# A change to a kernel

A Trainium2 kernel in raw Bass. Each change is traced through the code before it is run; then its result is given, and at the end why.

## The inputs

From the reference program:

~~~python
kernel_name = 'mk_xattn_seq_d1_seqx_r4_0bd340'
~~~

The reference program's inputs, by name, type and shape:

~~~text
x: float32 [8, 112, 256]
ctx_1024: float32 [8, 375, 256]
L0_xattn_W_qkv: float32 [768, 256]
L0_xattn_b_qkv: float32 [768]
L0_xattn_W_o: float32 [256, 256]
L0_xattn_b_o: float32 [256]
L0_xattn_ln_gamma: float32 [256]
L0_xattn_ln_beta: float32 [256]
~~~

## The kernel

This version passes the check below. Parts that the changes do not touch are left out, as marked.

~~~python
from contextlib import ExitStack
import numpy as np
import concourse.bass as bass
from concourse import mybir
F32 = mybir.dt.float32
F32R = mybir.dt.float32r
ACT = mybir.ActivationFunctionType
ALU = mybir.AluOpType
AX_X = mybir.AxisListType.X
B, Q, KV, D, H, DK = 8, 112, 375, 256, 16, 16
EPS = 1e-5
PART = 128
EC = D // PART
NC = 3
KC = KV // NC
KVP = KV + 1
NP = H // 2
NG = H // 4
UNITS = NG * NC
GB = 4
VW = DK + 1
SIDES = 2 * DK
KROW = NP * KVP
Q_STACKS = ((0, 1), (1, 1 + GB), (1 + GB, B))
NQ = len(Q_STACKS)
HP = NP // 2
SPREAD = PART // SIDES
PRODUCTS = ((0, 0), (0, 1), (1, 0))
AHEAD = 3
# ... lines 30 to 39 stand in the diff
EARLY_HEADS = 14
# ... lines 41 to 47 stand in the diff
M1_JOBS = [("K", 0, 1), ("V", 0, 1), ("Q", 1, 1), ("K", 2, 1), ("MT", 0, 1), ("V", 2, 1), ("Q", 2, 1)]
for _i in range(B - AHEAD):
# ... lines 50 to 53 left out
    M0_JOBS.append(("K", _i + AHEAD, 0))
    M1_JOBS.append(("K", _i + AHEAD, 1))
# ... lines 56 to 58 left out
    M0_JOBS.append(("V", _i + AHEAD, 0))
    M1_JOBS.append(("V", _i + AHEAD, 1))
M0_JOBS += [("OT", 4), ("MT", 6), ("OT", 5), ("OT", 6), ("OT_HALF", 0), ("ONT_HALF", 0)]
# ... lines 62 to 68 stand in the diff
    _h = MAX_HEADS[-1].stop if MAX_HEADS else EARLY_HEADS
    _i, _u = divmod(_n, UNITS)
    MAX_HEADS.append(range(_h, min(B * H, _h + (FIRST_HEADS[_i] if _i < len(FIRST_HEADS) else HEADS)[_u])))
assert MAX_HEADS[-1].stop == B * H
def build(nc, x_nat, xT, ctxT, wT, woT, b_cols, bv_cols, b_o, gamma, beta, out):
    ctx = ExitStack()
    with ctx:
        def sb(name, shape, dt=F32):
            return ctx.enter_context(nc.sbuf_tensor(name, shape, dt))
# ... lines 78 to 80 left out
        w_raw = pw[:, 0:EC * 3 * D].rearrange("p (e n) -> p e n", e=EC)
        p_tile = pw[:, :].rearrange("p (r j q) -> p r j q", r=PR, j=4)
        w_hl = [sb(f"w_hl{s}", [PART, EC, 3 * D], F32R) for s in range(2)]
        wo = sb("wo", [PART, EC, D])
        x_space = sb("x_space", [PART, B * D])
        x_raw = x_space[:, 0:EC * B * Q].rearrange("p (e n) -> p e n", e=EC)
        xb = x_space[0:Q, :].rearrange("q (b d) -> q b d", b=B)
        k_stack = [sb(f"k_stack{i}", [PART, NP, KVP], F32R) for i in range(3)]
# ... lines 89 to 102 stand in the diff
        bv = sb("bv", [PART, EC])
        bo_rows = sb("bo_rows", [Q, D])
        g_rows = sb("g_rows", [Q, D])
        be_rows = sb("be_rows", [Q, D])
# ... lines 107 to 116 stand in the diff
        z = [sb(f"z{i}", [Q, D]) for i in range(2)]
        stats = sb("stats", [Q, 6])
        mv = [sb(f"mv{i}", [Q, 2]) for i in range(2)]
        var_eps = sb("var_eps", [Q, 1])
        minus_half = sb("minus_half", [Q, 1])
        rstd = sb("rstd", [Q, 1])
        yo = [sb(f"yo{i}", [Q, D]) for i in range(2)]
# ... lines 124 to 126 left out
        mx_bank = [bank(f"mx_bank{i}") for i in range(MR)]
        pv_bank = bank("pv_bank")
# ... lines 129 to 133 left out
        q_in = [[sem(f"q_in{k}_{side}") for side in range(2)] for k in range(NQ)]
        k_in = [[sem(f"k_in{i}_{t}") for t in range(2)] for i in range(3)]
        shift_in = [sem(f"shift_in{i}") for i in range(2)]
        half_in = [sem(f"half_in{t}") for t in range(2)]
        stored = [sem(f"stored{i}") for i in range(2)]
        w_hi, w_lo, wv_lo, x_hi, x_lo = sem("w_hi"), sem("w_lo"), sem("wv_lo"), sem("x_hi"), sem("x_lo")
# ... lines 140 to 143 left out
        q_clear = [sem(f"q_clear{k}") for k in range(NQ)]
        v_ones, bv_ready = sem("v_ones"), sem("bv_ready")
        m_full = [sem(f"m_full{i}") for i in range(len(JOBS))]
        q_hi, q_lo, k_hi, k_lo = sem("q_hi"), sem("q_lo"), sem("k_hi"), sem("k_lo")
        k_taken = sem("k_taken")
        v_ready = sem("v_ready")
        max_full, max_read = sem("max_full"), sem("max_read")
        neg_hi, neg_ready, shift_ready = sem("neg_hi"), sem("neg_ready"), sem("shift_ready")
        st_full, exp_done, pv_done = sem("st_full"), sem("exp_done"), sem("pv_done")
# ... lines 153 to 157 left out
        half_taken, half_norm, half_normT = sem("half_taken"), sem("half_norm"), sem("half_normT")
        last_scaled, last_ready = sem("last_scaled"), sem("last_ready")
        rstd_ready, y_ready, y_scaled, yo_ready = sem("rstd_ready"), sem("y_ready"), sem("y_scaled"), sem("yo_ready")
        W_ORDER = (1, 0, 2)
# ... lines 162 to 173 stand in the diff
        def q_stack_of(b):
            return [b0 <= b < b1 for b0, b1 in Q_STACKS].index(True)
        def m_job(*job):
            m = [job in jobs for jobs in JOBS].index(True)
            return m, JOBS[m].index(job)
        last_read = {
            "Q": lambda k, t: (q_lo, 2 * k + t + 1),
            "K": lambda b, t: (k_lo, 2 * b + t + 1) if b < AHEAD else (k_taken, 2 * (b - AHEAD) + t + 1),
# ... lines 182 to 191 left out
        def wait_full(eng, *job):
            m, n = m_job(*job)
            eng.wait_ge(m_full[m], n + 1)
            return m_bank[m]
        def q_pair(a):
            return 2 * (a % HP) + a // HP
        def q_parts(k):
            return q_first if k == 0 else q_hl
        def q_width(k):
# ... lines 201 to 228 stand in the diff
            wsrc = wT.rearrange("(e p) n -> p e n", p=PART)
            xsrc = xT.rearrange("(e p) n -> p e n", p=PART)
            csrc = ctxT.rearrange("(e p) b n -> p e b n", p=PART)
            def load_x(k):
                sp.dma_start(x_raw[:, :, q_rows(k)], xsrc[:, :, q_rows(k)]).then_inc(x_in[k], 16)
            def load_context(b):
                if b >= 2:
                    sp.wait_ge(c_lo, b - 1)
                sp.dma_start(c_raw[b % 2][:, :, 0:KV], csrc[:, :, b, :]).then_inc(c_in[b % 2], 16)
            def load_w(k):
                sp.dma_start(w_raw[:, :, k * D:(k + 1) * D], wsrc[:, :, k * D:(k + 1) * D]).then_inc(w_in[k], 16)
# ... lines 240 to 247 left out
            def stack_k(b, t):
                sp.wait_ge(k_hi, 2 * b + t + 1)
                sp.wait_ge(k_lo, 2 * b + t + 1)
                if b >= 3:
                    sp.wait_ge(st_full, UNITS * (b - 3) + UNITS // 2 * (t + 1))
                else:
                    sp.wait_ge(k_ones[b], 1)
                for slot, part in enumerate((0, 1, 0)):
                    last = SPREAD * (SIDES - 1) + slot
                    sp.dma_start(
                        k_stack[b % 3][slot:last + 1:SPREAD, HP * t:HP * (t + 1), :].rearrange("r a n -> r (a n)")
                        .bitcast(F32),
                        k_hl[b % 2][:, part, t, :].bitcast(F32)).then_inc(k_in[b % 3][t], 16)
            def store(b):
                if b < B - 1:
                    sp.wait_ge(yo_ready, b + 1)
                else:
# ... lines 265 to 278 stand in the diff
                    stack_k(i + AHEAD - 1, 1)
# ... lines 280 to 286 stand in the diff
                    stack_k(i + AHEAD, 0)
            for b in range(3, B):
                store(b)
            for i in range(2):
                sp.wait_ge(stored[i], 16 * (B // 2))
        @block.gpsimd
        def _(pool):
            nc.gpsimd.memset(q_stack[0][:].bitcast(F32), 0.0).then_inc(q_clear[0], 1)
            nc.gpsimd.memset(k_stack[0][:].bitcast(F32), 1.0).then_inc(k_ones[0], 1)
            nc.gpsimd.memset(k_stack[1][:].bitcast(F32), 1.0).then_inc(k_ones[1], 1)
            at = slice(2 * D, 3 * D)
            pool.wait_ge(w_hi, W_ORDER.index(2) + 1)
            nc.gpsimd.tensor_tensor(w_hl[1][:, :, at], w_raw[:, :, at], w_hl[0][:, :, at].bitcast(F32),
                                    op=ALU.subtract).then_inc(wv_lo, 1)
            nc.gpsimd.memset(ident[:, :], 0.0).then_inc(ident_clear, 1)
            pool.wait_ge(ident_clear, 1)
# ... lines 303 to 310 stand in the diff
                                        c_hl[b % 2][:, 0, :, :].bitcast(F32), op=ALU.subtract).then_inc(c_lo, 1)
# ... lines 312 to 322 stand in the diff
                pool.dma_start(tile[:], source.partition_broadcast(Q)).then_inc(const_in, 16)
            pool.wait_ge(x_lo, 3)
# ... lines 325 to 332 stand in the diff
                                        op=ALU.subtract).then_inc(k_lo, 1)
            def bias_into_x():
# ... lines 335 to 348 left out
            def scale_rows(b):
# ... lines 350 to 356 left out
                                        op=ALU.mult).then_inc(y_scaled, 1)
                pool.wait_ge(y_scaled, b + 1)
# ... lines 359 to 371 stand in the diff
                    for t in range(2):
                        subtract_k(i + AHEAD, t)
# ... lines 374 to 378 left out
        def _(act):
            wsrc = wT.rearrange("(e p) n -> p e n", p=PART)
            def load_w(k):
                act.dma_start(w_raw[:, :, k * D:(k + 1) * D], wsrc[:, :, k * D:(k + 1) * D]).then_inc(w_in[k], 16)
            load_w(1)
# ... lines 384 to 390 stand in the diff
            def context_hi(b):
                act.wait_ge(c_in[b % 2], 16 * (b // 2 + 1))
# ... lines 393 to 395 left out
                    wait_full(act, "V", b - 2, 1)
                nc.scalar.copy(c_hl[b % 2][:, 0, :, :], c_raw[b % 2][:, :, :]).then_inc(c_hi, 1)
# ... lines 398 to 404 stand in the diff
                                     ACT.Identity,
                                     bias=bqk[:, t:t + 1]).then_inc(q_hi, 1)
            def k_hi_part(b, t):
                src = wait_full(act, "K", b, t)
                if b >= 2:
                    act.wait_ge(k_in[(b - 2) % 3][t], 48 * ((b - 2) // 3 + 1))
                nc.scalar.activation(k_hl[b % 2][:, 0, t, :], src[:, 0:KVP], ACT.Identity,
                                     bias=bqk[:, 2 + t:3 + t]).then_inc(k_hi, 1)
            def take_k(b, t):
                src = wait_full(act, "K", b, t)
                if b > AHEAD:
                    act.wait_ge(k_lo, 2 * (b - 1) + t + 1)
                nc.scalar.activation(k_full[:, t, :], src[:, 0:KVP], ACT.Identity,
                                     bias=bqk[:, 2 + t:3 + t]).then_inc(k_taken, 1)
            def v_part(b, n):
                src = wait_full(act, "V", b, n)
                if b >= VR:
# ... lines 422 to 430 stand in the diff
            x_hi_part(0)
            w_hi_part(0)
# ... lines 433 to 439 left out
            for n in range(2):
                v_part(0, n)
# ... lines 442 to 446 left out
                q_hi_part(1, t)
            v_part(1, 0)
# ... lines 449 to 463 stand in the diff
            context_hi(3)
            for t in range(2):
# ... lines 466 to 468 left out
            def take_o(b):
                act.wait_ge(pv_done, NG * (b + 1))
# ... lines 471 to 473 left out
                nc.scalar.copy(o_raw[b % 2][:, :], pv_bank[:, 0:NG * Q]).then_inc(o_raw_ready, 1)
            def take_half(k):
                b = B - 1
# ... lines 477 to 488 stand in the diff
            def take_o_norm_t(b, *job):
                src = wait_full(act, *job)
                if job[0] == "MT":
                    act.wait_ge(shift_ready, job[1] + 2)
                nc.scalar.copy(o_normT[b % 2][:, :, :],
                               src[:, 0:EC * Q].rearrange("p (k q) -> p k q", k=EC)).then_inc(o_normT_ready, 1)
            for i in range(B):
                for u in range(UNITS):
# ... lines 497 to 503 stand in the diff
                        ACT.Exp, scale=float(DK) ** -0.5).then_inc(exp_done, 1)
                    if u == 1 and i == 0:
                        stack_shift_half(1)
                    if u in (2, 3) and i == 0:
                        v_part(2, u - 2)
                    if u in (4, 5) and i == 0:
# ... lines 510 to 520 stand in the diff
                            take_o_norm_t(NORM_WITH[i + 1], "MT", i + 1)
                    if u == 5 and i == 5:
                        take_o_norm_t(3, "ONT", 3)
                    if u == 8 and i == B - 1:
# ... lines 525 to 533 stand in the diff
        @block.vector
        def _(dve):
            for i in range(2):
# ... lines 537 to 545 stand in the diff
                at = slice(k * D, (k + 1) * D)
                nc.vector.tensor_tensor(w_hl[1][:, :, at], w_raw[:, :, at], w_hl[0][:, :, at].bitcast(F32),
                                        op=ALU.subtract).then_inc(w_lo, 1)
            def context_lo(b):
                dve.wait_ge(c_hi, b + 1)
                nc.vector.tensor_tensor(c_hl[b % 2][:, 1, :, :], c_raw[b % 2][:, :, :],
                                        c_hl[b % 2][:, 0, :, :].bitcast(F32), op=ALU.subtract).then_inc(c_lo, 1)
            def q_lo_part(k, t):
                m, _ = m_job("Q", k, t)
                dve.wait_ge(q_hi, 2 * k + t + 1)
                n = Q_STACKS[k][1] - Q_STACKS[k][0]
                nc.vector.scalar_tensor_tensor(
# ... lines 558 to 560 left out
                    op0=ALU.add, op1=ALU.subtract).then_inc(q_lo, 1)
# ... lines 562 to 567 left out
            def round_k(b, t):
                dve.wait_ge(k_taken, 2 * (b - AHEAD) + t + 1)
                dve.wait_ge(k_in[(b - 2) % 3][t], 48 * ((b - 2) // 3 + 1))
                nc.vector.tensor_copy(k_hl[b % 2][:, 0, t, :], k_full[:, t, :]).then_inc(k_hi, 1)
            def bias_rows():
                src = wait_full(dve, "BIAS")
                dve.wait_ge(const_in, 48)
                nc.vector.tensor_tensor(bo_rows[:, :], src[0:Q, 0:D], bo_rows[:, :], op=ALU.add).then_inc(bias_ready, 1)
# ... lines 576 to 585 left out
            for i in range(1, VR):
                nc.vector.memset(v_sb[i][:, :, :, DK:VW], 1.0).then_inc(v_ones, 1)
# ... lines 588 to 590 left out
            def head_max(n):
                b, h = n // H, n % H
                dve.wait_ge(max_full, n + 1)
                nc.vector.tensor_reduce(mx[b % 2][:, h % 2, q_pair(h // 2):q_pair(h // 2) + 1], mx_bank[n % MR][0:Q, 0:KV],
                                        axis=AX_X, op=ALU.max, negate=True).then_inc(max_read, 1)
            def negate_half(t):
                dve.wait_ge(max_read, H // 2 * (t + 1))
                src = mx[0][:, :, t:NP:2]
                hi = neg_half[t][:, :, 0, :]
                nc.vector.tensor_tensor(hi, src, src, op=ALU.max).then_inc(neg_hi, 1)
                dve.wait_ge(neg_hi, t + 1)
# ... lines 602 to 619 stand in the diff
            def normalise(b):
                src = wait_full(dve, "OT", b)[0:Q, :].rearrange("p (h c) -> p h c", h=H)
                nc.vector.reciprocal(rden[:, :, :], src[:, :, DK:VW]).then_inc(rden_ready, 1)
                dve.wait_ge(rden_ready, b + 1)
                nc.vector.tensor_tensor(o_norm[b % 2][:, :, :], src[:, :, 0:DK],
                                        rden[:, :, :].to_broadcast([Q, H, DK]), op=ALU.mult
                                        ).then_inc(o_norm_ready, 1)
            def layer_norm(b):
                src = wait_full(dve, "OUT", b)
# ... lines 629 to 631 left out
                nc.vector.tensor_tensor(z[b % 2][:, :], src[0:Q, D:2 * D], xb[:, b, :], op=ALU.add).then_inc(z_ready, 1)
# ... lines 633 to 636 left out
            def take_bv():
                dve.wait_ge(bv_in, 32)
                for e in range(EC):
                    last = nc.vector.tensor_copy(bv_rows[:, e, :], bv[:, e:e + 1].to_broadcast([PART, Q]))
                last.then_inc(bv_ready, 1)
# ... lines 642 to 651 left out
            for i in range(B):
                for u in range(UNITS):
                    heads = MAX_HEADS[UNITS * i + u]
# ... lines 655 to 664 left out
                    if u == X1 and i == 1:
                        bias_rows()
                    if u == X1 and 3 <= i <= 5:
# ... lines 668 to 676 stand in the diff
                        normalise(i - 1)
# ... lines 678 to 681 left out
                    if u == X2 and i == 5:
# ... lines 683 to 685 left out
                    if u == 5 and i == B - 2:
                        nc.vector.memset(mx_bank[2][:, :], 0.0).then_inc(pv_clear, 1)
# ... lines 688 to 691 left out
            def normalise_half(k):
                src = wait_full(dve, "OT_HALF", k)[0:Q, 0:H // 2 * PART // 4].rearrange("p (h c) -> p h c", h=H // 2)
                at = slice(H // 2 * k, H // 2 * (k + 1))
                nc.vector.reciprocal(rden[:, at, :], src[:, :, DK:VW]).then_inc(rden_ready, 1)
# ... lines 696 to 703 left out
            last = wait_full(dve, "OUT", b)[0:Q, D:2 * D]
            nc.vector.bn_stats(stats[:, :], last).then_inc(stats_ready, 1)
# ... lines 706 to 720 left out
        def _(pe):
# ... lines 722 to 728 left out
            def project(dst, lhs, rhs, hi, rhs_lo, lhs_lo):
                for k, ((a, c), parts) in enumerate(zip(PRODUCTS, (hi, (rhs_lo,), (lhs_lo,)))):
                    for semaphore, count in parts:
                        pe.wait_ge(semaphore, count)
                    for e in range(EC):
                        last = nc.tensor.matmul(dst, lhs(a, e), rhs(c, e), start=(k + e == 0),
                                                stop=(k == len(PRODUCTS) - 1 and e == EC - 1))
                return last
            def w_split(k):
                return W_ORDER.index(k) + 1
# ... lines 739 to 745 stand in the diff
                project(dst[:, 0:KVP], lambda a, e: w_hl[a][:, e, D + t * PART:D + (t + 1) * PART],
                        lambda a, e: c_hl[b % 2][:, a, e, :],
                        ((c_hi, b + 1), (w_hi, w_split(1))), (c_lo, b + 1), (w_lo, w_split(1))).then_inc(full, 1)
            def v_project(b, c):
# ... lines 750 to 752 left out
                last = project(m_bank[m][0:KC, (c % 2) * D:(c % 2 + 1) * D],
                               lambda a, e: c_hl[b % 2][:, a, e, c * KC:(c + 1) * KC],
                               lambda a, e: w_hl[a][:, e, 2 * D:3 * D],
                               ((c_hi, b + 1), (w_hi, w_split(2))), (wv_lo, 1), (c_lo, b + 1))
                if c != 0:
                    last.then_inc(m_full[m], 1)
            def scores_for_max(n):
                b, h = n // H, n % H
# ... lines 761 to 778 stand in the diff
                nc.tensor.transpose(dst[0:2 * NP, 0:Q], neg_half[t][:, :, :, :].rearrange("q s l a -> q (s l a)").bitcast(F32),
                                    ident[0:Q, 0:Q]).then_inc(full, 1)
            def transpose_max(b):
                dst, full = claim("MT", b)
# ... lines 783 to 795 stand in the diff
                    if n >= 2:
                        pe.wait_ge(exp_done, n - 1)
                elif n < WIDE + len(wide_ring):
# ... lines 799 to 834 stand in the diff
                for g in range(NG):
                    last = nc.tensor.transpose(dst[0:Q, g * PART:(g + 1) * PART],
                                               o_raw[b % 2][:, g * Q:(g + 1) * Q], ident[:, :])
                last.then_inc(full, 1)
            def norm_columns(dst, b):
                pe.wait_ge(o_norm_ready, b + 1)
                flat = o_norm[b % 2][:, :, :].rearrange("q h d -> q (h d)")
                for k in range(EC):
                    last = nc.tensor.transpose(dst[:, k * Q:(k + 1) * Q], flat[:, k * PART:(k + 1) * PART],
                                               ident[0:Q, 0:Q])
                return last
            def transpose_o_norm(b):
                dst, full = claim("ONT", b)
                norm_columns(dst, b).then_inc(full, 1)
            def out_project(b):
                dst, full = claim("OUT", b)
                pe.wait_ge(o_normT_ready, b + 1)
                for k in range(EC):
                    last = nc.tensor.matmul(dst[0:Q, D:2 * D], o_normT[b % 2][:, k, :], wo[:, k, :],
                                            start=(k == 0), stop=(k == EC - 1))
# ... lines 855 to 861 stand in the diff
                                               ident[:, :])
                last.then_inc(full, 1)
            def residual():
                dst, _ = claim("OUT", B - 1)
                pe.wait_ge(max_read, B * H)
                pe.wait_ge(xb_ready, B)
                nc.tensor.matmul(dst[0:Q, D:2 * D], ident[0:Q, 0:Q], xb[:, B - 1, :], start=True, stop=False)
            def transpose_norm_half(k):
                dst, full = claim("ONT_HALF", k)
                pe.wait_ge(half_norm, k + 1)
                flat = o_norm[(B - 1) % 2][:, :, :].rearrange("q h d -> q (h d)")
                nc.tensor.transpose(dst[:, 0:Q], flat[:, k * PART:(k + 1) * PART], ident[0:Q, 0:Q]).then_inc(full, 1)
            def out_half(k):
                pe.wait_ge(half_normT, k + 1)
                m, _ = m_job("OUT", B - 1)
                last = nc.tensor.matmul(m_bank[m][0:Q, D:2 * D], o_normT[(B - 1) % 2][:, k, :], wo[:, k, :],
                                        start=False, stop=(k == 1))
                if k == 1:
                    last.then_inc(m_full[m], 1)
            def bias_of_values():
                pe.wait_ge(bv_ready, 1)
                dst, full = claim("BIAS")
                for e in range(EC):
                    last = nc.tensor.matmul(dst[0:Q, 0:D], bv_rows[:, e, :], wo[:, e, :], start=(e == 0),
                                            stop=(e == EC - 1))
                last.then_inc(full, 1)
# ... lines 888 to 900 left out
            for n in range(EARLY_HEADS):
                scores_for_max(n)
                if n in EARLY_JOBS:
                    kind, *at = EARLY_JOBS[n]
                    if n == 9:
                        pe.wait_ge(ident_ready, 1)
                    projects[kind](*at)
            pe.wait_ge(v_ready, 4)
            pe.wait_ge(pv_clear, 1)
            for i in range(B):
# ... lines 911 to 919 stand in the diff
                    if u == X1 and i == 1:
                        bias_of_values()
                    if u == X1 and 3 <= i <= 5:
                        out_project(i - 3)
                    if u == X2 and 1 <= i <= 4:
# ... lines 925 to 939 left out
                    if u == UNITS - 1 and i == B - 1:
# ... lines 941 to 957 stand in the diff
            out_half(1)
def by_stack(a):
    rest = a.shape[1:]
    return a.reshape(2, 4, 2, DK, *rest).transpose(0, 2, 3, 1, *range(4, 4 + len(rest))).reshape(D, *rest)
# ... lines 962 to 987 left out
~~~

## The check

Each version is built for the chip and then run in the instruction-level simulator with its race detector on. The run must end, and the outputs must be finite and agree with the reference within bounds. A version can fail by a data race, a semaphore race, a deadlock, NaN or inf, wrong values, a read of memory that it has not written, or a refusal by the build. The simulator fills memory that was never written with NaN and refuses most reads of bytes that still belong to an earlier tile. The race detector takes semaphore waits and drains, with what follows from them, as order. Queue order serves between TensorE's matmuls and transposes, except in the row-tile case below; on another engine it does not order a compute instruction's write after an earlier compute instruction's read, whatever the distance. It also counts as data races, when nothing orders them, two engines on one PSUM bank and 32-partition quadrant, reads included; two matmuls from different row tiles of one tiling mode into one bank and quadrant; and two Pool instructions in which different Q7 cores both read or both write the same 16 partitions, the cores being counted from each operand's start partition. A wait on an engine's compute instruction covers its earlier compute instructions. Most reads of SBUF or PSUM bytes last written under another tensor's name are refused, padding included.

## Change 1, to the kernel above

~~~diff
--- before.py
+++ after.py
@@ -30,10 +30,11 @@
 VR = AHEAD + 1
 PR = 3 * NC
 MR = 3
-X1, X2, U_K = 1, 7, 3
-V_UNITS = ((11, 11, 11), (10, 11, 11), (9, 10, 11))
+Q1_SPLIT = 5
+X1, X2 = 1, 7
+U_K = (3, 5)
+U_V = ((11, 11, 11), (10, 11, 11), (9, 10, 11))
 HALF = UNITS // 2
-V_SLOT = (0, 2, 1)
 NORM_WITH = {3: 0, 4: 1, 5: 2, 6: 4, 7: 5}
 U_MT = (11, 9, X2, X2, X2, X2, 6)
 U_NEGATE = (10, 8, 6, 6, 6, 6, 5)
@@ -41,7 +42,7 @@
 EARLY_JOBS = {1: ("Q", 1, 0), 3: ("Q", 1, 1), 5: ("V", 1, 0), 7: ("V", 1, 1), 9: ("MT", 0, 0), 10: ("V", 1, 2),
               11: ("K", 2, 0), 13: ("K", 2, 1)}
 FIRST_JOBS = {1: (("MT", 0, 1), ("V", 2, 0)), 2: (("V", 2, 1),), 3: (("V", 2, 2),), 4: (("Q", 2, 0),), 5: (("Q", 2, 1),)}
-FIRST_K = 6
+FIRST_K = (6, 8)
 S0_JOBS = [("Q", 0, 0), ("K", 1, 0), ("V", 1, 0), ("MT", 0, 0)]
 S1_JOBS = [("Q", 0, 1), ("K", 1, 1), ("V", 1, 1)]
 M0_JOBS = [("K", 0, 0), ("V", 0, 0), ("Q", 1, 0), ("K", 2, 0), ("V", 2, 0), ("Q", 2, 0)]
@@ -62,7 +63,7 @@
 M1_JOBS += [("OUT", 2), ("ONT", 3), ("OUT", 3), ("OUT", 4), ("MT", 7), ("OUT", 5), ("ONT", 6), ("OUT", 6), ("OT_HALF", 1),
             ("ONT_HALF", 1)]
 JOBS = (M0_JOBS, M1_JOBS, S0_JOBS, S1_JOBS, [("OUT", B - 1)])
-HEADS = (1, 1, 3, 1, 1, 1, 1, 1, 3, 1, 1, 1)
+HEADS = (1, 1, 2, 1, 1, 1, 2, 1, 3, 1, 1, 1)
 FIRST_HEADS = ((2, 1, 2, 2, 2, 2, 2, 2, 2, 1, 1, 1), (2, 2, 2, 2, 2, 1, 2, 1, 2, 2, 2, 2))
 MAX_HEADS = []
 for _n in range(B * UNITS):
@@ -89,14 +90,12 @@
         c_raw = [sb(f"c_raw{i}", [PART, EC, KVP]) for i in range(2)]
         c_hl = [sb(f"c_hl{i}", [PART, 2, EC, KVP], F32R) for i in range(2)]
         k_hl = [sb(f"k_hl{i}", [PART, 2, 2, KVP], F32R) for i in range(2)]
+        k_full = sb("k_full", [PART, 2, KVP])
         q_first = sb("q_first", [PART, 2, 2, 1, Q], F32R)
         q_hl = sb("q_hl", [PART, 2, 2, GB, Q], F32R)
-        q_stack = [sb("q_stack0", [PART, 2, NP, 1, Q], F32R)] + [sb(f"q_stack{k}", [PART, NP, b1 - b0, Q], F32R)
-                                                                 for k, (b0, b1) in enumerate(Q_STACKS) if k > 0]
-        x_hl_last = sb("x_hl_last", [PART, 2, EC, Q_STACKS[2][1] * Q - Q_STACKS[2][0] * Q], F32R)
-        x_hl_early = (q_stack[2][:, :, :, :].rearrange("p a b q -> p (a b q)")[:, 0:2 * EC * Q_STACKS[2][0] * Q]
-                      .rearrange("p (s e n) -> p s e n", s=2, e=EC))
-        k_full = sb("k_full", [PART, 2, KVP])
+        q_stack = [sb(f"q_stack{k}", [PART, 2, NP, b1 - b0, Q], F32R) for k, (b0, b1) in enumerate(Q_STACKS)]
+        x_hl = (q_stack[2][:, :, :, :, :].rearrange("p s a b q -> p (s a b q)")[:, 0:2 * EC * B * Q]
+                .rearrange("p (s e n) -> p s e n", s=2, e=EC))
         v_sb = [sb(f"v_sb{i}", [PART, NC, H, VW]) for i in range(VR)]
         ident = sb("ident", [PART, PART])
         bqk = sb("bqk", [PART, 4])
@@ -107,10 +106,10 @@
         mx = [sb(f"mx{i}", [Q, 2, NP]) for i in range(2)]
         neg_m = [sb(f"neg_m{i}", [Q, 2, 2, NP], F32R) for i in range(2)]
         shift = [sb(f"shift{i}", [2 * 2 * NP, Q], F32R) for i in range(2)]
-        neg_half = [sb(f"neg_half{t}", [Q, 2, 2, HP], F32R) for t in range(2)]
-        shift_half = sb("shift_half", [2 * NP, Q], F32R)
         o_raw = [sb(f"o_raw{i}", [PART, NG * Q]) for i in range(2)]
         bv_rows = o_raw[1][:, 0:EC * Q].rearrange("p (e q) -> p e q", e=EC)
+        neg_half = [sb(f"neg_half{t}", [Q, 2, 2, HP], F32R) for t in range(2)]
+        shift_half = [sb(f"shift_half{t}", [2 * NP, Q], F32R) for t in range(2)]
         rden = sb("rden", [Q, H, 1])
         o_norm = [sb(f"o_norm{i}", [Q, H, DK]) for i in range(2)]
         o_normT = [sb(f"o_normT{i}", [PART, EC, Q]) for i in range(2)]
@@ -162,12 +161,7 @@
         WIDE = UNITS * (B - 2) + HALF
         wide_ring = st_bank + mx_bank[0:1]
         def pv_of(b, g):
-            return mx_bank[2] if b == B - 1 and g == NG // 2 else pv_bank
-        def unit_of(b, half, c, side):
-            return UNITS * b + HALF * half + 2 * c + 1 - side
-        def x_hl(k):
-            return (x_hl_last[:, :, :, :] if k == 2 else
-                    x_hl_early[:, :, :, Q_STACKS[k][0] * Q:Q_STACKS[k][1] * Q])
+            return pv_bank if b < B - 1 or g < NG // 2 else mx_bank[2]
         def st_of(n):
             return st_bank[n % 2] if n < WIDE else wide_ring[(n - WIDE) % len(wide_ring)]
         WARM = 4
@@ -201,28 +195,19 @@
             return (Q_STACKS[k][1] - Q_STACKS[k][0]) * Q
         def q_rows(k):
             return slice(Q_STACKS[k][0] * Q, Q_STACKS[k][1] * Q)
-        def stack_first_q(queue, side):
-            queue.wait_ge(q_hi, 2)
-            queue.wait_ge(q_lo, 2)
-            queue.wait_ge(q_clear[0], 1)
+        def stack_q(queue, k, side):
+            n = Q_STACKS[k][1] - Q_STACKS[k][0]
+            queue.wait_ge(q_hi, 2 * k + 2)
+            queue.wait_ge(q_lo, 2 * k + 2)
+            queue.wait_ge(q_clear[k], 2 if k == 1 else 1)
             for slot, part in enumerate((0, 0, 1)):
                 first = SPREAD * DK * side + slot
-                to = q_stack[0][first:first + SPREAD * (DK - 1) + 1:SPREAD, side, :, :, :]
+                to = q_stack[k][first:first + SPREAD * (DK - 1) + 1:SPREAD, side, :, :, :]
                 at = 64 * side
                 queue.dma_start(
                     to.rearrange("d a b q -> d a (b q)").bitcast(F32),
-                    q_first[at:at + 64, part, :, :, :].rearrange("r t b q -> r t (b q)").bitcast(F32)
-                ).then_inc(q_in[0][side], 16)
-        def stack_q(queue, k):
-            n = Q_STACKS[k][1] - Q_STACKS[k][0]
-            queue.wait_ge(q_hi, 2 * k + 2)
-            queue.wait_ge(q_lo, 2 * k + 2)
-            queue.wait_ge(q_clear[k], 1)
-            for slot, part in enumerate((0, 0, 1)):
-                to = q_stack[k][slot:slot + SPREAD * (SIDES - 1) + 1:SPREAD, :, :, :]
-                queue.dma_start(
-                    to.rearrange("d a b q -> d a (b q)").bitcast(F32),
-                    q_hl[:, part, :, 0:n, :].rearrange("r t b q -> r t (b q)").bitcast(F32)).then_inc(q_in[k][0], 16)
+                    q_parts(k)[at:at + 64, part, :, 0:n, :].rearrange("r t b q -> r t (b q)").bitcast(F32)
+                ).then_inc(q_in[k][side], 16)
         block = ctx.enter_context(nc.Block())
         @block.sync
         def _(sp):
@@ -265,14 +250,15 @@
                     sp.wait_ge(last_ready, 1)
                 sp.dma_start(out[b], yo[b % 2][:, :]).then_inc(stored[b % 2], 16)
             stack_k(0, 0)
-            stack_first_q(sp, 0)
+            stack_q(sp, 0, 0)
             stack_k(0, 1)
             load_context(3)
             for t in range(2):
                 stack_k(1, t)
-            stack_q(sp, 1)
-            stack_k(2, 0)
-            stack_k(2, 1)
+            for side in range(2):
+                stack_q(sp, 1, side)
+            for t in range(2):
+                stack_k(2, t)
             load_context(4)
             for i in range(B):
                 if i >= 1 and i + AHEAD - 1 < B:
@@ -280,7 +266,8 @@
                 if i + AHEAD + 2 < B:
                     load_context(i + AHEAD + 2)
                 if i == 1:
-                    stack_q(sp, 2)
+                    for side in range(2):
+                        stack_q(sp, 2, side)
                 if 3 <= i <= 5:
                     store(i - 3)
                 if i + AHEAD < B:
@@ -303,8 +290,9 @@
             nc.gpsimd.affine_select(out=ident[:, :], in_=ident[:, :], compare_op=ALU.not_equal, fill=1.0,
                                     base=0, pattern=[[-1, PART]], channel_multiplier=1).then_inc(ident_ready, 1)
             nc.gpsimd.memset(minus_half[:, :], -0.5).then_inc(half_ready, 1)
-            stack_first_q(pool, 1)
-            nc.gpsimd.memset(q_stack[1][:, :, :, :].bitcast(F32), 0.0).then_inc(q_clear[1], 1)
+            stack_q(pool, 0, 1)
+            nc.gpsimd.memset(q_stack[1][:, 0, Q1_SPLIT:NP, :, :].bitcast(F32), 0.0)
+            nc.gpsimd.memset(q_stack[1][:, 1, :, :, :].bitcast(F32), 0.0).then_inc(q_clear[1], 1)
             def context_lo(b):
                 pool.wait_ge(c_hi, b + 1)
                 nc.gpsimd.tensor_tensor(c_hl[b % 2][:, 1, :, :], c_raw[b % 2][:, :, :],
@@ -312,11 +300,12 @@
             pool.wait_ge(c_lo, 2)
             context_lo(2)
             nc.gpsimd.memset(k_stack[2][:].bitcast(F32), 1.0).then_inc(k_ones[2], 1)
-            context_lo(3)
             pool.wait_ge(x_lo, 2)
             pool.wait_ge(x_hi, 3)
-            nc.gpsimd.tensor_tensor(x_hl(2)[:, 1, :, :], x_raw[:, :, q_rows(2)], x_hl(2)[:, 0, :, :].bitcast(F32),
+            at = q_rows(2)
+            nc.gpsimd.tensor_tensor(x_hl[:, 1, :, at], x_raw[:, :, at], x_hl[:, 0, :, at].bitcast(F32),
                                     op=ALU.subtract).then_inc(x_lo, 1)
+            context_lo(3)
             for tile, source in ((bv, bv_cols), (wo, woT.rearrange("(e p) n -> p e n", p=PART))):
                 pool.dma_start(tile[:], source).then_inc(bv_in, 16)
             for tile, source in ((bo_rows, b_o), (g_rows, gamma), (be_rows, beta)):
@@ -325,8 +314,11 @@
             pool.dma_start(xb[:, :, :], x_nat.rearrange("b q d -> q b d")).then_inc(xb_in, 16)
             def clear_q():
                 for t in range(2):
-                    wait_full(pool, "Q", 1, t)
-                nc.gpsimd.memset(q_stack[2][:, :, :, :].bitcast(F32), 0.0).then_inc(q_clear[2], 1)
+                    wait_full(pool, "Q", 2, t)
+                for side in range(2):
+                    for a in range(NP):
+                        last = nc.gpsimd.memset(q_stack[2][:, side, a, :, :].bitcast(F32), 0.0)
+                last.then_inc(q_clear[2], 1)
             def subtract_k(b, t):
                 pool.wait_ge(k_hi, 2 * b + t + 1)
                 nc.gpsimd.tensor_tensor(k_hl[b % 2][:, 1, t, :], k_full[:, t, :], k_hl[b % 2][:, 0, t, :].bitcast(F32),
@@ -359,13 +351,13 @@
                 nc.gpsimd.tensor_tensor(yo[b % 2][:, :], yo[b % 2][:, :], be_rows[:, :],
                                         op=ALU.add).then_inc(yo_ready, 1)
             for i in range(B):
-                if i == 0:
-                    clear_q()
                 if 3 <= i <= 5:
                     inverse_deviation(i - 3)
                     scale_rows(i - 3)
                 if i + AHEAD + 1 < B:
                     context_lo(i + AHEAD + 1)
+                if i == 0:
+                    clear_q()
                 if i == 1:
                     bias_into_x()
                 if i + AHEAD < B:
@@ -384,7 +376,7 @@
             act.dma_start(bqk[:, :], b_cols).then_inc(bqk_in, 16)
             def x_hi_part(k):
                 act.wait_ge(x_in[k], 16)
-                nc.scalar.copy(x_hl(k)[:, 0, :, :], x_raw[:, :, q_rows(k)]).then_inc(x_hi, 1)
+                nc.scalar.copy(x_hl[:, 0, :, q_rows(k)], x_raw[:, :, q_rows(k)]).then_inc(x_hi, 1)
             def w_hi_part(k):
                 act.wait_ge(w_in[k], 16)
                 nc.scalar.copy(w_hl[0][:, :, k * D:(k + 1) * D], w_raw[:, :, k * D:(k + 1) * D]).then_inc(w_hi, 1)
@@ -398,7 +390,8 @@
             def q_hi_part(k, t):
                 src = wait_full(act, "Q", k, t)
                 if k == 2:
-                    act.wait_ge(q_in[1][0], 48)
+                    for side in range(2):
+                        act.wait_ge(q_in[1][side], 48)
                 n = Q_STACKS[k][1] - Q_STACKS[k][0]
                 nc.scalar.activation(q_parts(k)[:, 0, t, 0:n, :],
                                      src[:, 0:q_width(k)].rearrange("p (b q) -> p b q", b=n),
@@ -422,9 +415,9 @@
                     act.wait_ge(pv_done, NG * (b - VR + 1))
                 else:
                     act.wait_ge(v_ones, b + 1)
-                chunks = NC - 1 if n == 0 else 1
-                to = v_sb[b % VR][0:KC, n:NC:2, :, 0:DK]
-                nc.scalar.copy(to, src[0:KC, 0:chunks * D].rearrange("p (c h d) -> p c h d", c=chunks, h=H)
+                c0, chunks = (0, 2) if n == 0 else (2, 1)
+                nc.scalar.copy(v_sb[b % VR][0:KC, c0:c0 + chunks, :, 0:DK],
+                               src[0:KC, 0:chunks * D].rearrange("p (c h d) -> p c h d", c=chunks, h=H)
                                ).then_inc(v_ready, 1)
             context_hi(0)
             w_hi_part(1)
@@ -449,15 +442,14 @@
             x_hi_part(2)
             def stack_shift_half(t):
                 act.wait_ge(shift_ready, t + 1)
-                rows = (shift[0], shift_half)[t]
                 for side in range(2):
-                    first = 2 * DK * SPREAD // 2 * side + SPREAD - 1
-                    act.dma_start(q_stack[0][first:first + SIDES + 1:SIDES, side, t:NP:2, 0, :].bitcast(F32),
-                                  rows[NP * side:NP * (side + 1), :].bitcast(F32)).then_inc(half_in[t], 16)
+                    act.dma_start(q_stack[0][SPREAD - 1:2 * SPREAD:SPREAD, side, t:NP:2, 0, :].bitcast(F32),
+                                  shift_half[t][NP * side:NP * (side + 1), :].bitcast(F32)).then_inc(half_in[t], 16)
             def stack_shift(b):
                 k = q_stack_of(b)
                 act.wait_ge(shift_ready, b + 2)
-                act.dma_start(q_stack[k][SPREAD - 1:SPREAD + 3 * SIDES:SIDES, :, b - Q_STACKS[k][0], :].bitcast(F32),
+                act.dma_start(q_stack[k][SPREAD - 1:2 * SPREAD:SPREAD, :, :, b - Q_STACKS[k][0], :]
+                              .rearrange("l s a q -> l (s a) q").bitcast(F32),
                               shift[b % 2][:, :].bitcast(F32)).then_inc(shift_in[b % 2], 16)
             stack_shift_half(0)
             v_part(1, 1)
@@ -477,12 +469,8 @@
                 act.wait_ge(pv_done, NG * b + NG // 2 * (k + 1))
                 if k == 0:
                     wait_full(act, "OT", b - 2)
-                    at = slice(0, NG // 2 * Q)
-                    nc.scalar.copy(o_raw[b % 2][:, at], pv_bank[:, at]).then_inc(half_taken, 1)
-                else:
-                    for g in range(NG // 2, NG):
-                        at = slice(g * Q, (g + 1) * Q)
-                        nc.scalar.copy(o_raw[b % 2][:, at], pv_of(b, g)[:, at]).then_inc(half_taken, 1)
+                at = slice(NG // 2 * Q * k, NG // 2 * Q * (k + 1))
+                nc.scalar.copy(o_raw[b % 2][:, at], pv_of(b, NG // 2 * k)[:, at]).then_inc(half_taken, 1)
             def take_half_t(k):
                 src = wait_full(act, "ONT_HALF", k)
                 nc.scalar.copy(o_normT[(B - 1) % 2][:, k, :], src[:, 0:Q]).then_inc(half_normT, 1)
@@ -497,7 +485,7 @@
                     n = UNITS * i + u
                     act.wait_ge(st_full, n + 1)
                     if n >= PR:
-                        act.wait_ge(pv_done, NG // 2 * ((n - PR) // HALF + 1))
+                        act.wait_ge(pv_done, (n - PR) // NC + 1)
                     nc.scalar.activation(
                         p_tile[0:KC, n % PR, :, :],
                         st_of(n)[0:KC, 0:4 * Q].rearrange("p (j q) -> p j q", j=4),
@@ -510,11 +498,10 @@
                         q_hi_part(2, u - 4)
                     if u == (X1 if i < B - 1 else X1 + 2) and i >= 1:
                         take_o(i - 1)
-                    if u == (FIRST_K if i == 0 else X1 + 1) and i + AHEAD + 1 < B:
+                    if u == (6 if i == 0 else X1 + 1) and i + AHEAD + 1 < B:
                         context_hi(i + AHEAD + 1)
-                    if u == (FIRST_K if i == 0 else U_K) + 2 and i + AHEAD < B:
-                        for t in range(2):
-                            take_k(i + AHEAD, t)
+                    if u in (FIRST_K if i == 0 else U_K) and i + AHEAD < B:
+                        take_k(i + AHEAD, (FIRST_K if i == 0 else U_K).index(u))
                     if i + 1 < B and u == min(U_MT[i] + 1, UNITS - 1):
                         stack_shift(i + 1)
                         if i + 1 in NORM_WITH:
@@ -525,9 +512,10 @@
                         take_o_norm_t(B - 2, "ONT", B - 2)
                     if u == 9 and i == B - 1:
                         take_half(0)
-                    if u == UNITS - 1 and i + AHEAD < B:
+                    if i + AHEAD < B:
                         for n in range(2):
-                            v_part(i + AHEAD, n)
+                            if u == U_V[min(i, 2)][n + 1]:
+                                v_part(i + AHEAD, n)
             take_half_t(0)
             take_half(1)
             take_half_t(1)
@@ -537,9 +525,11 @@
                 nc.vector.memset(c_raw[i][:, :, KV:KVP], 0.0).then_inc(c_pad, 1)
             nc.vector.memset(v_sb[0][:, :, :, :], 1.0).then_inc(v_ones, 1)
             nc.vector.memset(pv_bank[:, :], 0.0).then_inc(pv_clear, 1)
+            nc.vector.memset(q_stack[1][:, 0, 0:Q1_SPLIT, :, :].bitcast(F32), 0.0).then_inc(q_clear[1], 1)
             def x_lo_part(k):
                 dve.wait_ge(x_hi, k + 1)
-                nc.vector.tensor_tensor(x_hl(k)[:, 1, :, :], x_raw[:, :, q_rows(k)], x_hl(k)[:, 0, :, :].bitcast(F32),
+                at = q_rows(k)
+                nc.vector.tensor_tensor(x_hl[:, 1, :, at], x_raw[:, :, at], x_hl[:, 0, :, at].bitcast(F32),
                                         op=ALU.subtract).then_inc(x_lo, 1)
             def w_lo_part(k):
                 dve.wait_ge(w_hi, W_ORDER.index(k) + 1)
@@ -602,18 +592,16 @@
                 nc.vector.tensor_tensor(neg_half[t][:, :, 1, :], src, hi.bitcast(F32), op=ALU.subtract).then_inc(neg_ready, 1)
             def negate(b):
                 dve.wait_ge(max_read, H * (b + 1))
-                hi = neg_m[b % 2][:, :, 0, :]
+                hi = neg_m[b % 2][:, 0, :, :]
                 nc.vector.tensor_tensor(hi, mx[b % 2][:, :, :], mx[b % 2][:, :, :], op=ALU.max).then_inc(neg_hi, 1)
                 dve.wait_ge(neg_hi, b + 2)
-                nc.vector.tensor_tensor(neg_m[b % 2][:, :, 1, :], mx[b % 2][:, :, :], hi.bitcast(F32),
+                nc.vector.tensor_tensor(neg_m[b % 2][:, 1, :, :], mx[b % 2][:, :, :], hi.bitcast(F32),
                                         op=ALU.subtract).then_inc(neg_ready, 1)
             def take_shift_half(t):
                 src = wait_full(dve, "MT", 0, t)
-                nc.vector.tensor_copy((shift[0][0:2 * NP, :], shift_half[:, :])[t], src[0:2 * NP, 0:Q]).then_inc(shift_ready, 1)
+                nc.vector.tensor_copy(shift_half[t][:, :], src[0:2 * NP, 0:Q]).then_inc(shift_ready, 1)
             def take_shift(b):
                 src = wait_full(dve, "MT", b)
-                if b == 2:
-                    dve.wait_ge(half_in[0], 32)
                 if b >= 3:
                     dve.wait_ge(shift_in[b % 2], 16 * ((b - 1) // 2))
                 nc.vector.tensor_copy(shift[b % 2][:, :], src[0:2 * 2 * NP, D:D + Q]).then_inc(shift_ready, 1)
@@ -668,9 +656,8 @@
                         layer_norm(i - 3)
                     if i + 1 < B and u == U_NEGATE[i]:
                         negate(i + 1)
-                    if u == (FIRST_K if i == 0 else U_K) + 3 and i + AHEAD < B:
-                        for t in range(2):
-                            round_k(i + AHEAD, t)
+                    if u - 1 in (FIRST_K if i == 0 else U_K) and i + AHEAD < B:
+                        round_k(i + AHEAD, (FIRST_K if i == 0 else U_K).index(u - 1))
                     if i + 1 < B and u == U_MT[i]:
                         take_shift(i + 1)
                     if u == X2 and 1 <= i <= 4:
@@ -739,7 +726,7 @@
             def q_project(k, t):
                 dst, full = claim("Q", k, t)
                 project(dst[:, 0:q_width(k)], lambda a, e: w_hl[a][:, e, t * PART:(t + 1) * PART],
-                        lambda a, e: x_hl(k)[:, a, e, :],
+                        lambda a, e: x_hl[:, a, e, q_rows(k)],
                         ((x_hi, k + 1), (w_hi, w_split(0))), (x_lo, k + 1), (w_lo, w_split(0))).then_inc(full, 1)
             def k_project(b, t):
                 dst, full = claim("K", b, t)
@@ -761,18 +748,14 @@
                 if h % (H // 2) == 0:
                     pe.wait_ge(k_in[b % 3][h // (H // 2)], 48 * (b // 3 + 1))
                 k = q_stack_of(b)
-                if b == 0 and h < 2:
-                    pe.wait_ge(q_in[0][h], 48)
-                if b >= 1 and b == Q_STACKS[k][0] and h == 0:
-                    pe.wait_ge(q_in[k][0], 48)
+                if h < 2 and b == Q_STACKS[k][0]:
+                    pe.wait_ge(q_in[k][h], 48)
                 if n >= MR:
                     pe.wait_ge(max_read, n - MR + 1)
                 side = h % 2
-                rows = slice(64 * side, 64 * side + 64) if b >= 1 else slice(0, PART)
-                q = (q_stack[0][rows, side, q_pair(h // 2), 0, :] if b == 0 else
-                     q_stack[k][rows, q_pair(h // 2), b - Q_STACKS[k][0], :])
-                nc.tensor.matmul(mx_bank[n % MR][0:Q, 0:KVP], q, k_stack[b % 3][rows, h // 2, :],
-                                 start=True, stop=True).then_inc(max_full, 1)
+                nc.tensor.matmul(mx_bank[n % MR][0:Q, 0:KVP],
+                                 q_stack[k][:, side, q_pair(h // 2), b - Q_STACKS[k][0], :],
+                                 k_stack[b % 3][:, h // 2, :], start=True, stop=True).then_inc(max_full, 1)
             def transpose_max_half(t):
                 dst, full = claim("MT", 0, t)
                 pe.wait_ge(neg_ready, t + 1)
@@ -783,13 +766,13 @@
                 pe.wait_ge(neg_ready, b + 2)
                 if b in NORM_WITH:
                     norm_columns(dst, NORM_WITH[b])
-                nc.tensor.transpose(dst[0:2 * 2 * NP, D:D + Q], neg_m[b % 2][:, :, :, :].rearrange("q s l a -> q (s l a)").bitcast(F32),
+                nc.tensor.transpose(dst[0:2 * 2 * NP, D:D + Q], neg_m[b % 2][:, :, :, :].rearrange("q l s a -> q (l s a)").bitcast(F32),
                                     ident[0:Q, 0:Q]).then_inc(full, 1)
-            def shifted_scores(i, u, heads):
-                n, half, c, side = UNITS * i + u, u // HALF, u % HALF // 2, 1 - u % 2
+            def shifted_scores(i, u):
+                n, g, c = UNITS * i + u, u // NC, u % NC
                 qk = q_stack_of(i)
                 if i == 0 and u % HALF == 0:
-                    pe.wait_ge(half_in[half], 32)
+                    pe.wait_ge(half_in[u // HALF], 32)
                 if i >= 1 and u == 0:
                     pe.wait_ge(shift_in[i % 2], 16 * ((i + 1) // 2))
                 if n < WIDE + 2:
@@ -799,36 +782,27 @@
                     pe.wait_ge(max_read, B * H)
                 else:
                     pe.wait_ge(exp_done, n - len(wide_ring) + 1)
-                rows = slice(64 * side, 64 * side + 64)
-                for p in range(HP):
-                    a = HP * half + p
-                    q = (q_stack[0][rows, side, q_pair(a), 0, :] if i == 0 else
-                         q_stack[qk][rows, q_pair(a), i - Q_STACKS[qk][0], :])
-                    last = nc.tensor.matmul(st_of(n)[0:KC, p * Q:(p + 1) * Q],
-                                            k_stack[i % 3][rows, a, c * KC:(c + 1) * KC], q, start=True, stop=True)
-                    if p == 0:
-                        for h in heads:
-                            scores_for_max(h)
+                for k in range(2):
+                    last = nc.tensor.matmul(st_of(n)[0:KC, k * 2 * Q:(k + 1) * 2 * Q],
+                                            k_stack[i % 3][:, 2 * g + k, c * KC:(c + 1) * KC],
+                                            q_stack[qk][:, :, q_pair(2 * g + k), i - Q_STACKS[qk][0], :], start=True, stop=True)
                 last.then_inc(st_full, 1)
-            def values(b, half, chunks=range(NC)):
-                pe.wait_ge(exp_done, unit_of(b, half, chunks[-1], 0) + 1)
-                if half == 0 and chunks[0] == 0:
+            def values(b, g, chunks=range(NC)):
+                pe.wait_ge(exp_done, UNITS * b + NC * g + chunks[-1] + 1)
+                if g == 0 and chunks[0] == 0:
                     pe.wait_ge(v_ready, 2 * b + 2)
                     if b >= 1:
                         pe.wait_ge(o_raw_ready, b)
-                if b == B - 1 and half == 1 and chunks[0] == 0:
+                if b == B - 1 and g == NG // 2:
                     pe.wait_ge(pv_clear, 2)
-                for g in (2 * half, 2 * half + 1):
-                    if b == B - 1 and g == NG - 1 and chunks[0] == 0:
-                        pe.wait_ge(half_taken, 1)
-                    for c in chunks:
-                        for j in range(4):
-                            last = nc.tensor.matmul(pv_of(b, g)[32 * j:32 * j + VW, g * Q:(g + 1) * Q],
-                                                    v_sb[b % VR][0:KC, V_SLOT[c], 4 * g + j, :],
-                                                    p_tile[0:KC, unit_of(b, half, c, j % 2) % PR, 2 * (g % 2) + j // 2, :],
-                                                    start=(c == 0), stop=(c == NC - 1))
-                    if chunks[-1] == NC - 1:
-                        last.then_inc(pv_done, 1)
+                for c in chunks:
+                    for j in range(4):
+                        last = nc.tensor.matmul(pv_of(b, g)[32 * j:32 * j + VW, g * Q:(g + 1) * Q],
+                                                v_sb[b % VR][0:KC, c, 4 * g + j, :],
+                                                p_tile[0:KC, (UNITS * b + NC * g + c) % PR, j, :],
+                                                start=(c == 0), stop=(c == NC - 1))
+                if chunks[-1] == NC - 1:
+                    last.then_inc(pv_done, 1)
             def transpose_o(b):
                 dst, full = claim("OT", b)
                 pe.wait_ge(o_raw_ready, b + 1)
@@ -855,7 +829,7 @@
                 last.then_inc(full, 1)
             def transpose_half(k):
                 dst, full = claim("OT_HALF", k)
-                pe.wait_ge(half_taken, 2 * k + 1)
+                pe.wait_ge(half_taken, k + 1)
                 for g in range(2):
                     at = (NG // 2 * k + g) * Q
                     last = nc.tensor.transpose(dst[0:Q, g * PART:(g + 1) * PART], o_raw[(B - 1) % 2][:, at:at + Q],
@@ -911,9 +885,14 @@
                 for u in range(UNITS):
                     n = UNITS * i + u
                     heads = MAX_HEADS[n]
-                    shifted_scores(i, u, heads[:1])
-                    if u % HALF == 1 + (n > WIDE) and n > 2:
-                        values(*divmod(n // HALF - 1, 2))
+                    shifted_scores(i, u)
+                    for h in heads[:1]:
+                        scores_for_max(h)
+                    if i == B - 1 and u in (5, 8, 11):
+                        values(i, u // NC - 1)
+                    elif u % HALF == 1 + (n > WIDE) and n > 2 and not (i == B - 1 and u > 2):
+                        for group in (n // NC - 2, n // NC - 1):
+                            values(*divmod(group, NG))
                     if i == 0:
                         for kind, *at in FIRST_JOBS.get(u, ()):
                             projects[kind](*at)
@@ -941,17 +920,17 @@
                         transpose_half(0)
                         residual()
                     if i + AHEAD < B:
-                        first = FIRST_K if i == 0 else U_K
-                        if u in range(first, first + 2):
-                            k_project(i + AHEAD, u - first)
+                        for t in range(2):
+                            if u == (FIRST_K if i == 0 else U_K)[t]:
+                                k_project(i + AHEAD, t)
                         for c in range(NC):
-                            if u == V_UNITS[min(i, 2)][c]:
+                            if u == U_V[min(i, 2)][c]:
                                 v_project(i + AHEAD, c)
                     for h in heads[1:]:
                         scores_for_max(h)
             transpose_norm_half(0)
-            values(B - 1, 1, range(NC - 1))
-            values(B - 1, 1, range(NC - 1, NC))
+            values(B - 1, NG - 1, range(NC - 1))
+            values(B - 1, NG - 1, range(NC - 1, NC))
             out_half(0)
             transpose_half(1)
             transpose_norm_half(1)
~~~

### Trace

1. Hunks in diff order.
 - Constants: adds `Q1_SPLIT`; `U_K`, `FIRST_K` become pairs; `V_UNITS` becomes `U_V`; `V_SLOT` goes.
 - `HEADS` changes at u=2 (3 to 2) and u=6 (1 to 2). `U_NEGATE` and `FIRST_HEADS` are untouched.
 - SBUF: every `q_stack` gets a side axis over 128 rows; `x_hl` is one view in `q_stack[2]`; `shift_half` becomes two tensors.
 - `unit_of` and the old `x_hl` function go; `pv_of` now gives `mx_bank[2]` for both last groups of the last batch.
 - `stack_q` serves every stack and side, using `q_in[k][side]` and `q_clear[k]`.
 - SP: both sides are stacked. Pool: split clear of `q_stack[1]`, `x_lo` before `context_lo(3)`, later `clear_q`.
 - ACT: shift rows 3 and 7, `v_part` slots, exp waits, `take_k` and `v_part` units, `take_half`.
 - DVE: part of a clear, `neg_m` order, `take_shift_half`, `round_k` units.
 - PE: full-row score matmuls, group-wise `values`, new job units.

2. Space. `q_stack` is now 7168 + 28672 + 21504 = 57344 bytes per partition. The other large tensors are 16128 for `p_tile`, 12288 for `w_hl`, 36096 for `k_stack`, 30080 for `c_raw`, `c_hl` and `k_hl`, 13056 for `v_sb`, 8192 for `x_space`, 11968 for `k_full`, `q_first` and `q_hl`, and about 20 KB of small ones. The sum is near 205000 bytes. The Trainium skill's SBUF page gives about 208 KiB usable, 212992 bytes, so it fits by more than 5 KiB, taking `pw` at the size of its `p_tile` view.

3. Score layout. Do the stacked rows still meet? K rows are 4r+slot, r = 0..31, with slot 3 left at 1.0. For side 1, slot 0, `first` is 64, so q lands on rows 64, 68, ..., 124 of `[.., 1, ..]`, where K's side-1 rows stand. The other rows are zero by the memset. Shift rows `SPREAD - 1:2 * SPREAD:SPREAD` are 3 and 7, on both sides, each against a K row of ones. The order `(l s a)` of `neg_m`, with `hi = neg_m[b % 2][:, 0, :, :]`, matches `"l s a q -> l (s a) q"`. For batch 0, `shift_half[t][NP*side:NP*(side+1)]` holds l by four pairs, matching two rows by `t:NP:2`. The values agree.

4. Output columns. In `shifted_scores`, k and side give column block 2k+side, and head 4g+2k+side is `4 * g + j` in `values`. `p_tile` slot (12b+3g+c) % 9 is read where n % 9 was written.

5. `q_stack` clears. Are all bytes written before a read? DVE clears side 0, pairs 0..4; Pool clears pairs 5..7 and side 1; `stack_q` waits for 2 on `q_clear[1]`. Pool's first memset carries no increment, but its next one does, and a wait covers earlier compute instructions of that engine. PE waits `q_in[k][h]` at 48 for h = 0 and 1, before either side's first read. Closed.

6. `x_hl` over `q_stack[2]`. Can the clear destroy x still needed? `wait_full(pool, "Q", 2, t)` follows the last projection that reads it, and PE's earlier Q projections come before on that queue. The names agree, since `x_hl` is a view of the same tensor. `q_hi_part(2)` waits 48 on both sides before overwriting `q_hl`. That line holds.

7. Pool order in batch 0. `context_lo(4)` now precedes `clear_q`. It needs `context_hi(4)`, at ACT u=6, while Q 2 is projected at PE u=4 and 5. No cycle shows in the printed lines. `x_lo` for part 2 before `context_lo(3)` needs only `x_hi` 3, which ACT issues before `context_hi(3)`.

8. Probability ring. At n=9, exp waits `pv_done` 1, and PE runs groups 0 and 1 at n=7. At n=15 it waits 3, and group 2 is issued at n=13. `stack_k(3, 0)` waits `st_full` 6, which covers groups 0 and 1, that is pairs 0..3. These counts work.

9. `HEADS` feeds `MAX_HEADS`, whose running totals must meet the waits of `negate`. Start: `EARLY_HEADS` = 14. `FIRST_HEADS[0]` sums to 20, giving 34; `FIRST_HEADS[1]` sums to 22, giving 56. `HEADS` sums to 16, so batches 2 to 5 end at 72, 88, 104 and 120. Batch 6 begins with head 120 and has eight heads left. The closing assertion holds, as the last stop is 128.

10. Does each `negate(i+1)` come after its heads? It waits `dve.wait_ge(max_read, H * (b + 1))`.
 - i=0, u=10: 14+19 = 33 against 32.
 - i=1, u=8: 34+15 = 49 against 48.
 - i=2, u=6: 56 + (1+1+2+1+1+1+1 = 8) = 64 against 64, the second head of u=6 coming after `negate`.
 - i=3, 4, 5, u=6: 80, 96 and 112 against 80, 96 and 112.
 - i=6, u=5: 120 + (1+1+2+1+1+1 = 7) = 127 against 128.

 The last one is short by one. With the old tuple the six terms were 1+1+3+1+1+1 = 8, giving exactly 128, which is why the earlier kernel got through.

11. Following it. `U_NEGATE[6]` is 5 and `if i + 1 < B and u == U_NEGATE[i]` is true at i=6, so DVE reaches `negate(7)` in unit 77 and waits for `max_read` 128. Only `head_max` increments `max_read`, and it runs on DVE. Head 127 is in `MAX_HEADS[78]`, the next unit of the same DVE loop. DVE therefore stands at a wait that only its own later instruction can meet. The lines that call `head_max` are left out, but `heads = MAX_HEADS[UNITS * i + u]` just above them is the range for this unit, and it stops at 127 for u=5.

12. Could another engine free it? PE may issue `scores_for_max(127)` in unit 78 and raise `max_full` to 128, but no other engine raises `max_read`. PE's `transpose_max(7)` needs `neg_ready`, which comes from the blocked `negate`. ACT then stops for missing PE results, and the stores of the last batches never complete.

13. Remaining places. `round_k` at `u - 1` in the pair follows `take_k` at u. `v_part` at `U_V[n + 1]` follows the chunk that raises `m_full`. In the tail, `half_taken` counts one per half, matching `k + 1` in `transpose_half`. No race earlier than batch 6 is seen in the printed lines, though the order of the hidden job entries cannot be checked.

14. Weighing. The layout rewrite is consistent, and its space, clears and waits close. The `HEADS` edit leaves one head for u=6 of batch 6 while `U_NEGATE` still asks for all 128 at u=5. That holds on every schedule, since it is program order on one engine against its own semaphore. The forecast is a hang on DVE at `negate(7)`, the only doubt being the unprinted `head_max` loop.

Verdict before the run: it deadlocks (chance of passing: 4 in 100).

### Result

The version deadlocked.

~~~text
DeadlockException: Deadlock detected!
simulate(): machine quiescent with 11 timeline(s) still parked — deadlock:
  Core 0: DVE waits for an instruction of its own.
  Core 0: DVE is stuck at I-1335 (TensorTensor, kernel.py:596): max_read (Sem161) is 127 and must be >= 128. DVE I-1340 (TensorReduce, kernel.py:584) would add 1, but comes 3 instructions after this wait, on the same engine.
  Core 0: PL is stuck at I-364 (TensorScalarPtr, kernel.py:336): mv_ready (Sem176) is 5 and must be >= 6. DVE I-1351 (BNStatsAggregate, kernel.py:624) would add 1, but comes 9 instructions after I-1335, where DVE is stuck; 2 more instructions would add to it.
  Core 0: PE is stuck at I-2833 (EventSemaphore, just before kernel.py:817): neg_ready (Sem163) is 8 and must be >= 9. DVE I-1337 (TensorTensor, kernel.py:598) would add 1, but comes 1 instruction after I-1335, where DVE is stuck.
  Core 0: SP is stuck at I-208 (DMACopy, kernel.py:251): yo_ready (Sem187) is 5 and must be >= 6. PL I-373 (TensorTensor, kernel.py:351) would add 1, but comes 5 instructions a
~~~

## Trying a fix

Steps 10 and 11 found this fault. DVE's I-1335 is `negate(7)`, holding `max_read` at 127 against 128; I-1340 is head 127's reduction in the next unit. PL, PE and the printed part of the cut SP line wait behind it. Restoring `HEADS` supplies eight heads by u=5.

~~~diff
--- before.py
+++ after.py
@@ -64,5 +64,5 @@
             ("ONT_HALF", 1)]
 JOBS = (M0_JOBS, M1_JOBS, S0_JOBS, S1_JOBS, [("OUT", B - 1)])
-HEADS = (1, 1, 2, 1, 1, 1, 2, 1, 3, 1, 1, 1)
+HEADS = (1, 1, 3, 1, 1, 1, 1, 1, 3, 1, 1, 1)
 FIRST_HEADS = ((2, 1, 2, 2, 2, 2, 2, 2, 2, 1, 1, 1), (2, 2, 2, 2, 2, 1, 2, 1, 2, 2, 2, 2))
 MAX_HEADS = []
~~~

Batch 6 starts at head 120 and its first six units now hold 8 heads, so `max_read` reaches 128 at u=5. The sum stays 16. Delaying `negate(7)` to u=6 instead would leave the memset of `mx_bank[2]` at u=5 without that wait, though `normalise(5)` at u=4 waits on `rden_ready` after head 125's read. Space and `q_stack` are untouched. The remaining risk is a fault in the new tail or left-out lines that the hang hid. Chance of passing: 84 in 100.

The patched version passed the check.

The run confirms that eight heads by u=5 of batch 6 let `negate(7)` through, and that nothing later in the simulated run fails; the patched version was not run on a chip. The patch cures the fault and adds no wait. It gives up the change's whole `HEADS` line, the only line taken back. Moving `negate(7)` to u=6 was weighed in the forecast, not run.

## Why change 1 failed

An engine cannot pass a wait that only its own later instruction meets; the code and the message decide this. Before the change the first six entries of `HEADS` gave exactly 8, with no head to spare. The Trainium skill's big-picture page gives each engine its own instruction stream, and its PSUM page calls the VectorE queue strict FIFO, so a chip would hang as well (not run).

The trace in hindsight. The cause was reached directly. Step 10 decided it by recounting every `negate` against the cumulative heads. Step 11 rightly placed the wait in unit 77 and head 127 in `MAX_HEADS[78]`, and step 12 rightly had PE stop for `neg_ready`. One clause is too strong: step 7 says the moved `x_lo` subtraction "needs only `x_hi` 3", but `pool.wait_ge(x_lo, 2)` stands before it as well; Pool passed both waits, as the message has it stopped later at `mv_ready`.

Step 11 rested on left-out lines for the `head_max` calls; the message settles this by placing the TensorReduce after the wait. Step 13 left the hidden job entries open; the patched version passes with the same layout and job changes, so they raise no failure in the check. Step 2's space sum used the view's size for `pw`, whose allocation is not printed; the build accepted it.

To carry over. When a per-unit work table is rebalanced, recompute its running total at every wait on that work's semaphore, down to the last batch; an equal sum per batch does not keep the prefixes that a same-engine wait needs.
